# A change to a kernel

A Trainium2 kernel in Tile for eight cores. Each change is traced through the code before it is run; then its result is given, and at the end why.

## The inputs

From the reference program:

~~~python
kernel_name = 'mk_perceiver_d1_seqx_r8_58e566'
~~~

The reference program's inputs, by name, type and shape, before any split over the cores:

~~~text
x: bfloat16 [32, 64, 256]
ctx_2048: bfloat16 [32, 1601, 256]
L0_xattn_wq: bfloat16 [256, 256]
L0_xattn_bq: bfloat16 [256]
L0_xattn_wkv: bfloat16 [512, 256]
L0_xattn_bkv: bfloat16 [512]
L0_xattn_wp: bfloat16 [256, 256]
L0_xattn_bp: bfloat16 [256]
L0_attn_x_proj_w: bfloat16 [160, 256]
L0_attn_dt_proj_w: bfloat16 [256, 128]
L0_attn_dt_proj_b: bfloat16 [256]
L0_attn_A_log: bfloat16 [256, 16]
L0_attn_D_param: bfloat16 [256]
L0_ffn_gate_w: bfloat16 [64, 256]
L0_ffn_w_gate: bfloat16 [64, 96, 256]
L0_ffn_w_up: bfloat16 [64, 96, 256]
L0_ffn_w_down: bfloat16 [64, 256, 96]
~~~

## The kernel

This version passes the check below.

~~~python
import numpy as np
import ml_dtypes
import concourse.bass as bass
import concourse.tile as tile
from concourse import mybir
BF = mybir.dt.bfloat16
F32 = mybir.dt.float32
AF = mybir.ActivationFunctionType
OP = mybir.AluOpType
AX = mybir.AxisListType
PSUM = bass.MemoryType.PSUM
MAGIC = 12582912.0
KEYS = 1601
KT = 13
def input_shard_spec():
    return {
        "x": (("core_a", "core_b", "hbm"), None, None),
        "ctx_2048": (("core_a", "core_b", "hbm"), None, None),
    }
def _consts():
    p = np.arange(128)
    ident = np.eye(128)
    mask4 = ((p[:, None] // 16) % 4 == np.arange(4)[None, :])
    red = (p[:, None] % 8 == np.arange(8)[None, :])
    tri = (p[:, None] < p[None, :])
    c = np.concatenate([ident, mask4, red, tri], axis=1).astype(np.float32)
    return c.astype(ml_dtypes.bfloat16)
def kernel(tc, ins, outs):
    nc = tc.nc
    P = {k.replace("L0_", ""): v for k, v in ins.items()}
    out = outs[0]
    from contextlib import ExitStack
    from itertools import chain, zip_longest
    def zip_gens(*gens):
        for _ in zip_longest(*gens):
            yield
    es = ExitStack()
    with es:
        ec = es.enter_context
        cp = ec(tc.tile_pool(name="const", bufs=1))
        wp_ = ec(tc.tile_pool(name="work", bufs=2))
        lp = ec(tc.tile_pool(name="late", bufs=2))
        att_es = ec(ExitStack())
        atp = att_es.enter_context(tc.tile_pool(name="att", bufs=1))
        sp = ec(tc.tile_pool(name="spsum", bufs=2, space=PSUM))
        mp = ec(tc.tile_pool(name="mpsum", bufs=2, space=PSUM))
        ap_ = ec(tc.tile_pool(name="apsum", bufs=2, space=PSUM))
        def misc(shape, dt=F32):
            return mp.tile(shape, dt, name="misc", tag="misc")
        nc.scalar.preload_act_table_set("natural_log_exp_and_others")
        eps = cp.tile([128, 1], F32, name="eps")
        nc.gpsimd.memset(eps[:], 1e-5)
        mhalf = cp.tile([128, 1], F32, name="mhalf")
        nc.gpsimd.memset(mhalf[:], -0.5)
        x_t = cp.tile([128, 2, 256], BF, name="x_t")
        for p in range(2):
            nc.sync.dma_start(x_t[:, p, :], P["x"][2 * p : 2 * p + 2].rearrange("b l d -> (b l) d"))
        wq_n = cp.tile([128, 2, 256], BF, name="wq_n")
        nc.sync.dma_start(wq_n[:], P["xattn_wq"].rearrange("(t p) d -> p t d", p=128))
        cst_d = nc.inline_tensor(_consts(), name="cst_tab")
        cst = cp.tile([128, 268], BF, name="cst")
        nc.sync.dma_start(cst[:], cst_d[:, :])
        ident = cst[:, 0:128]
        red = cst[:, 132:140]
        tri = cst[:, 140:268]
        mask4 = cp.tile([128, 4], F32, name="mask4")
        nc.vector.tensor_copy(mask4[:], cst[:, 128:132])
        lastk = cp.tile([4, 256], BF, name="lastk")
        nc.sync.dma_start(lastk[:], P["ctx_2048"][:, 1600, :])
        wkvT = cp.tile([128, 2, 512], BF, name="wkvT")
        nc.sync.dma_start_transpose(wkvT[:], P["xattn_wkv"][:, :])
        cT = []
        def load_ctx(b):
            cT.append(atp.tile([128, 2, 1616], BF, name=f"cT{b}", tag="cT", bufs=3))
            nc.sync.dma_start_transpose(cT[b][:, :, 0:1600], P["ctx_2048"][b, 0:1600, :])
        for b in range(3):
            load_ctx(b)
        wp_n = cp.tile([128, 2, 256], BF, name="wp_n")
        nc.gpsimd.dma_start(wp_n[:], P["xattn_wp"].rearrange("(t p) d -> p t d", p=128))
        col = cp.tile([128, 4, 2], BF, name="col")
        with nc.allow_non_contiguous_dma("small vectors"):
            nc.gpsimd.dma_start(col[:, 0, :], P["xattn_bq"].rearrange("(t p) -> p t", p=128))
            nc.gpsimd.dma_start(col[:, 1, :], P["attn_dt_proj_b"].rearrange("(t p) -> p t", p=128))
            nc.gpsimd.dma_start(col[:, 2, :], P["attn_D_param"].rearrange("(t p) -> p t", p=128))
        colf = cp.tile([128, 4, 2], F32, name="colf")
        nc.vector.tensor_copy(colf[:, 0:3, :], col[:, 0:3, :])
        bv_b = cp.tile([128, 256], BF, name="bv_b")
        nc.gpsimd.dma_start(bv_b[:], P["xattn_bkv"][256:512].partition_broadcast(128))
        bp_b = cp.tile([128, 256], BF, name="bp_b")
        nc.gpsimd.dma_start(bp_b[:], P["xattn_bp"][0:256].partition_broadcast(128))
        alog = cp.tile([128, 2, 16], BF, name="alog")
        nc.gpsimd.dma_start(alog[:], P["attn_A_log"].rearrange("(t p) n -> p t n", p=128))
        xpT = cp.tile([128, 2, 160], BF, name="xpT")
        nc.sync.dma_start_transpose(xpT[:], P["attn_x_proj_w"][:, :])
        dtpT = cp.tile([128, 1, 256], BF, name="dtpT")
        nc.sync.dma_start_transpose(dtpT[:], P["attn_dt_proj_w"][:, :])
        gwT = cp.tile([128, 2, 64], BF, name="gwT")
        nc.sync.dma_start_transpose(gwT[:], P["ffn_gate_w"][:, :])
        wgT = cp.tile([128, 2, 6144], BF, name="wgT")
        wuT = cp.tile([128, 2, 6144], BF, name="wuT")
        wdT = cp.tile([128, 2, 48, 128], BF, name="wdT")
        wg_f = P["ffn_w_gate"].rearrange("e f d -> (e f) d")
        wu_f = P["ffn_w_up"].rearrange("e f d -> (e f) d")
        def load_wd(t):
            wdN = cp.tile([128, 64, 96], BF, name="wdN", tag="wdN")
            nc.gpsimd.dma_start(wdN[:], P["ffn_w_down"][:, t * 128 : (t + 1) * 128, :].rearrange("e d f -> d e f"))
            return wdN
        wdN = load_wd(0)
        for s in range(4):
            if s == 2:
                nc.sync.dma_start_transpose(wdT[:, 0], wdN[:].rearrange("d e f -> d (e f)"))
                wdN = load_wd(1)
            nc.sync.dma_start_transpose(wgT[:, :, s * 1536 : (s + 1) * 1536], wg_f[s * 1536 : (s + 1) * 1536, :])
            nc.sync.dma_start_transpose(wuT[:, :, s * 1536 : (s + 1) * 1536], wu_f[s * 1536 : (s + 1) * 1536, :])
        nc.sync.dma_start_transpose(wdT[:, 1], wdN[:].rearrange("d e f -> d (e f)"))
        def ln_stats(src, name, r=slice(0, 128)):
            st = wp_.tile([128, 6], F32, name=f"st_{name}", tag="st")
            mv = wp_.tile([128, 2], F32, name=f"mv_{name}", tag="mv")
            nc.vector.bn_stats(st[r], src)
            nc.vector.bn_aggr(mv[r], st[r])
            return mv
        def ln_rstd(mv, r=slice(0, 128), on_act=True):
            if on_act:
                nc.scalar.activation(mv[r, 1:2], mv[r, 1:2], AF.Ln, bias=eps[r])
                nc.scalar.activation(mv[r, 1:2], mv[r, 1:2], AF.Exp, scale=-0.5)
            else:
                nc.gpsimd.tensor_tensor(mv[r, 1:2], mv[r, 1:2], eps[r], OP.add)
                nc.gpsimd.tensor_tensor(mv[r, 1:2], mv[r, 1:2], mhalf[r], OP.pow)
        def quant(src, name, dq, perm=False, r=slice(0, 128)):
            am = wp_.tile([128, 1], F32, name=f"am_{name}", tag="am")
            nc.vector.tensor_reduce(am[r], src, AX.X, OP.max, apply_absolute_value=True)
            s = wp_.tile([128, 1], F32, name=f"s_{name}", tag="qs")
            nc.vector.tensor_scalar(s[r], am[r], 1.0 / 127.0, 1e-8, OP.mult, OP.max)
            inv = wp_.tile([128, 1], F32, name=f"inv_{name}", tag="qinv")
            nc.vector.reciprocal(inv[r], s[r])
            y = wp_.tile([128, 256], F32, name=f"y_{name}", tag="qy")
            nc.vector.tensor_scalar(y[r], src, inv[r], MAGIC, OP.mult, OP.add)
            nc.vector.tensor_scalar(y[r], y[r], MAGIC + 127.0, MAGIC - 127.0, OP.min, OP.max)
            q = wp_.tile([128, 256], BF, name=f"q_{name}", tag="qq")
            if perm:
                nc.vector.tensor_scalar(
                    q[:].rearrange("p (h a d) -> p h a d", h=2, d=16), y[:].rearrange("p (a h d) -> p h a d", h=2, d=16),
                    MAGIC, s[:], OP.subtract, OP.mult,
                )
            elif dq:
                nc.vector.tensor_scalar(q[r], y[r], MAGIC, s[r], OP.subtract, OP.mult)
            else:
                nc.vector.tensor_scalar(q[r], y[r], MAGIC, None, OP.subtract)
            return q, s
        def transpose2(src, dst, r=slice(0, 128)):
            n = r.stop - r.start
            ps = misc([128, 2, n], BF)
            for t in range(2):
                nc.tensor.transpose(ps[:, t, :], src[r, t * 128 : (t + 1) * 128], ident[r, r])
            nc.vector.tensor_copy(dst, ps[:])
        xdT = cp.tile([128, 2, 256], BF, name="xdT")
        wqT = cp.tile([128, 2, 256], BF, name="wqT")
        wpT = cp.tile([128, 2, 256], BF, name="wpT")
        qbd = atp.tile([128, 2, 4, 4, 64], BF, name="qbd")
        def x_side(p):
            mv = ln_stats(x_t[:, p, :], f"x{p}")
            yield
            ln_rstd(mv)
            xn = wp_.tile([128, 256], F32, name="xn", tag="xn")
            nc.vector.tensor_scalar(xn[:], x_t[:, p, :], mv[:, 0:1], mv[:, 1:2], OP.subtract, OP.mult)
            yield
            q, _ = quant(xn[:], f"x{p}", True)
            yield
            transpose2(q, xdT[:, :, p * 128 : (p + 1) * 128])
            yield
        def w_side(src, dst, name, perm):
            for p in range(2):
                q, _ = quant(src[:, p, :], f"{name}{p}", True, perm=perm)
                yield
                transpose2(q, dst[:, :, p * 128 : (p + 1) * 128])
                yield
        bqm = cp.tile([128, 2, 4], F32, name="bqm")
        for t in range(2):
            nc.gpsimd.tensor_tensor(bqm[:, t, :], mask4[:], colf[:, 0, t : t + 1].to_broadcast([128, 4]), OP.mult)
        def q_side(p):
            for t in range(2):
                ps = misc([128, 128])
                for k in range(2):
                    nc.tensor.matmul(
                        ps[:], wqT[:, k, t * 128 : (t + 1) * 128], xdT[:, k, p * 128 : (p + 1) * 128], start=(k == 0), stop=(k == 1)
                    )
                for h in range(4):
                    o_ = qbd[:, t, 2 * p : 2 * p + 2, h, :]
                    i_ = ps[:].rearrange("p (b q) -> p b q", b=2)
                    if t == 1 and p == 0:
                        nc.scalar.activation(o_, i_, AF.Identity, scale=mask4[:, h : h + 1], bias=bqm[:, t, h : h + 1])
                    else:
                        nc.vector.tensor_scalar(o_, i_, colf[:, 0, t : t + 1], mask4[:, h : h + 1], OP.add, OP.mult)
                yield
        lastTs = cp.tile([128, 2, 4], BF, name="lastTs")
        def last_keys():
            lastT = misc([128, 2, 4], BF)
            for t in range(2):
                nc.tensor.transpose(lastT[:, t, :], lastk[:, t * 128 : (t + 1) * 128], ident[0:4, 0:4])
            nc.vector.tensor_copy(lastTs[:], lastT[:])
            for b in range(3):
                nc.vector.tensor_copy(cT[b][:, :, 1600:1601], lastTs[:, :, b : b + 1])
        def run(*gens):
            for g in gens:
                for _ in g:
                    pass
        asel = cp.tile([128, 2, 16, 16, 8], BF, name="asel")
        diagD = cp.tile([128, 2, 128], BF, name="diagD")
        rsel = cp.tile([128, 16, 16, 8], BF, name="rsel")
        xbc = cp.tile([128, 2, 2, 16, 8], BF, name="xbc")
        x1 = [cp.tile([128, 256], F32, name=f"x1_{p}") for p in range(2)]
        x2 = x1
        def scan_consts():
            for p in range(2):
                nc.gpsimd.tensor_tensor(x1[p][:], x_t[:, p, :], bp_b[:], OP.add)
            aneg = cp.tile([128, 2, 16], F32, name="aneg")
            nc.scalar.activation(aneg[:], alog[:], AF.Exp)
            anb = cp.tile([128, 2, 16], BF, name="anb")
            nc.gpsimd.tensor_scalar(anb[:], aneg[:], -1.0, None, OP.mult)
            for t in range(2):
                nc.gpsimd.tensor_tensor(
                    asel[:, t],
                    ident.rearrange("p (g j) -> p g j", j=8).unsqueeze(2).to_broadcast([128, 16, 16, 8]),
                    anb[:, t, :].unsqueeze(1).unsqueeze(3).to_broadcast([128, 16, 16, 8]),
                    OP.mult,
                )
            nc.gpsimd.tensor_copy(rsel[:], ident.rearrange("p (g j) -> p g j", j=8).unsqueeze(2).to_broadcast([128, 16, 16, 8]))
            for k in range(2):
                nc.gpsimd.tensor_copy(
                    xbc[:, k], xpT[:, k, 128:160].rearrange("p (i n) -> p i n", i=2).unsqueeze(3).to_broadcast([128, 2, 16, 8])
                )
            for t in range(2):
                nc.gpsimd.tensor_scalar(diagD[:, t, :], ident, colf[:, 2, t : t + 1], None, OP.mult)
        vt = [atp.tile([128, KT, 16, 17], BF, name=f"vt{i}") for i in range(2)]
        kts = [atp.tile([128, 2, KEYS], BF, name=f"kts{i}") for i in range(2)]
        for i in range(2):
            nc.gpsimd.memset(vt[i][:, :, :, 16:17], 1.0)
        def evac(dst, src, act):
            if act:
                nc.scalar.copy(dst, src)
            else:
                nc.vector.tensor_copy(dst, src)
        def kproj(b, c0, t, act=False):
            n = min(512, KEYS - c0)
            ps = misc([128, 512])
            for k in range(2):
                nc.tensor.matmul(
                    ps[:, :n], wkvT[:, k, t * 128 : (t + 1) * 128], cT[b][:, k, c0 : c0 + n], start=(k == 0), stop=(k == 1)
                )
            evac(kts[b % 2][:, t, c0 : c0 + n], ps[:, :n], act)
        def vproj(b, k0, act=False):
            v_ = vt[b % 2]
            ps = misc([128, 2, 256])
            nk = min(2, KT - k0)
            for i in range(nk):
                kn = min(128, KEYS - (k0 + i) * 128)
                for k in range(2):
                    nc.tensor.matmul(
                        ps[:kn, i, :], cT[b][:, k, (k0 + i) * 128 : (k0 + i) * 128 + kn], wkvT[:, k, 256:512], start=(k == 0), stop=(k == 1)
                    )
            if nk == 2:
                evac(v_[:, k0 : k0 + 2, :, 0:16], ps[:].rearrange("p i (h d) -> p i h d", d=16), act)
            else:
                nc.vector.tensor_copy(v_[:kn, k0, :, 0:16], ps[:kn, 0, :].rearrange("p (h d) -> p h d", d=16))
        def kv_units(b):
            u = []
            for c in range(4):
                u += [(kproj, b, c * 512, 0), (kproj, b, c * 512, 1), (vproj, b, 4 * c)]
                if c < 3:
                    u.append((vproj, b, 4 * c + 2))
            return u
        def scores(i):
            b, k = divmod(i, KT)
            kt_ = kts[b % 2]
            kn = min(128, KEYS - k * 128)
            s = sp.tile([128, 2, 2, 256], F32, name="s", tag="s")
            for t in range(2):
                for r in range(2):
                    nc.tensor.matmul(
                        s[:kn, r, t, :],
                        kt_[64 * r : 64 * r + 64, t, k * 128 : k * 128 + kn],
                        qbd[64 * r : 64 * r + 64, t, b].rearrange("p h q -> p (h q)"),
                        start=True, stop=True, tile_position=(64 * r, 0),
                    )
            return s
        def weights(i, s):
            kn = min(128, KEYS - (i % KT) * 128)
            e = atp.tile([128, 2, 2, 256], BF, name="e", tag="e", bufs=3)
            nc.scalar.activation(e[:kn], s[:kn], AF.Exp, scale=0.25)
            return e
        def values(i, e, o_ps):
            b, k = divmod(i, KT)
            kn = min(128, KEYS - k * 128)
            for hp in range(8):
                t, r, h2 = hp // 4, (hp % 4) // 2, hp % 2
                nc.tensor.matmul(
                    o_ps[:, hp, :],
                    e[:kn, r, t, h2 * 128 : h2 * 128 + 128],
                    vt[b % 2][:kn, k, 2 * hp : 2 * hp + 2, :].rearrange("p h d -> p (h d)"),
                    start=(k == 0 and hp == 0), stop=(k == KT - 1), skip_group_check=True,
                )
        o_tok = [cp.tile([128, 2, 8, 16], F32, name=f"o_tok{p}") for p in range(2)]
        def normalize(b, o_ps):
            j = b % 2
            rec = wp_.tile([128, 8], F32, name="rec", tag="rec")
            for h2 in range(2):
                r = slice(64 * h2, 64 * h2 + 64)
                nc.vector.reciprocal(rec[r], o_ps[r, :, 16 + 17 * h2])
                nc.vector.tensor_tensor(
                    o_tok[b // 2][64 * j : 64 * j + 64, h2], o_ps[r, :, 17 * h2 : 17 * h2 + 16],
                    rec[r].unsqueeze(2).to_broadcast([64, 8, 16]), OP.mult,
                )
        def post_attn(p, r):
            o = o_tok[p]
            nc.gpsimd.tensor_tensor(o[r], o[r], bv_b[r].rearrange("p (a h d) -> p h a d", h=2, d=16), OP.add)
            q, s = quant(o[r].rearrange("p a h d -> p (a h d)"), f"o{p}_{r.start}", False, r=r)
            yield
            yield
            yield
            oT = wp_.tile([128, 2, 128], BF, name="oT", tag="oT")
            transpose2(q, oT[:, :, r], r)
            yield
            ps = misc([128, 256])
            for k in range(2):
                nc.tensor.matmul(ps[r], oT[:, k, r], wpT[:, k, :], start=(k == 0), stop=(k == 1))
            nc.vector.scalar_tensor_tensor(x1[p][r], ps[r], s[r], x1[p][r], OP.mult, OP.add)
            yield
        def mamba(p, r, tail=False):
            n = r.stop - r.start
            ng = 512 // n
            nm = f"{p}_{r.start}"
            mv = ln_stats(x1[p][r], f"m{nm}", r)
            yield
            ln_rstd(mv, r, on_act=not tail)
            xm = wp_.tile([128, 256], BF, name="xm", tag="xm")
            nc.vector.tensor_scalar(xm[r], x1[p][r], mv[r, 0:1], mv[r, 1:2], OP.subtract, OP.mult)
            yield
            yield
            xmT = wp_.tile([128, 2, n], BF, name="xmT", tag="xmT")
            transpose2(xm, xmT[:], r)
            yield
            dl = misc([128, 3, n])
            for k in range(2):
                nc.tensor.matmul(dl[:, 0, :], xpT[:, k, 0:128], xmT[:, k, :], start=(k == 0), stop=(k == 1))
            for i in range(2):
                for k in range(2):
                    nc.tensor.matmul(dl[:, 1 + i, :], xbc[:, k, i].rearrange("p n j -> p (n j)"), xmT[:, k, :], start=(k == 0), stop=(k == 1))
            bcs = wp_.tile([128, 3, n], BF, name="bcs", tag="bcs")
            nc.vector.tensor_copy(bcs[:], dl[:])
            yield
            dtp = misc([128, 2, n])
            for t in range(2):
                nc.tensor.matmul(dtp[:, t, :], dtpT[:, 0, t * 128 : (t + 1) * 128], bcs[:, 0, :], start=True, stop=True)
            z = wp_.tile([128, 2, n], F32, name="z", tag="z")
            for t in range(2):
                nc.vector.tensor_scalar(z[:, t, :], dtp[:, t, :], colf[:, 1, t : t + 1], None, OP.add)
            za = wp_.tile([128, 2, n], F32, name="za", tag="za")
            nc.vector.scalar_tensor_tensor(za[:], z[:], -1.0, z[:], OP.mult, OP.min)
            yield
            if tail:
                nc.scalar.preload_act_table_set("natural_log_exp_and_others")
            nc.scalar.activation(za[:], za[:], AF.Exp)
            nc.scalar.activation(za[:], za[:], AF.Ln, bias=1.0)
            dt_ = wp_.tile([128, 2, n], BF, name="dt", tag="dt")
            nc.vector.scalar_tensor_tensor(dt_[:], z[:], 0.0, za[:], OP.max, OP.add)
            dtx = wp_.tile([128, 2, n], BF, name="dtx", tag="dtx")
            nc.vector.tensor_tensor(dtx[:], dt_[:], xmT[:], OP.mult)
            yield
            y_ps = ap_.tile([128, 512], F32, name="y_ps", tag="acc")
            for t in range(2):
                nc.tensor.matmul(y_ps[r, t * 128 : (t + 1) * 128], xmT[:, t, :], diagD[:, t, :], start=(t == 0), stop=False, skip_group_check=True)
            pend = None
            for t in range(2):
                for c in range(16 // (2 * ng)):
                    ab = lp.tile([128, 2 * ng, n], F32, name="ab", tag="ab")
                    bx = lp.tile([128, 2 * ng, n], BF, name="bx", tag="bx")
                    for i in range(2):
                        g0 = (c * 2 + i) * ng
                        sl = slice(i * ng, (i + 1) * ng)
                        da = misc([128, ng, n])
                        for g in range(ng):
                            nc.tensor.matmul(da[:, g, :], asel[:, t, g0 + g].rearrange("p n j -> p (n j)"), dt_[:, t, :], start=True, stop=True)
                        nc.scalar.activation(ab[:, sl, :], da[:], AF.Exp)
                        dx = misc([128, ng, n])
                        for g in range(ng):
                            nc.tensor.matmul(dx[:, g, :], rsel[:, g0 + g].rearrange("p n j -> p (n j)"), dtx[:, t, :], start=True, stop=True)
                        nc.vector.tensor_tensor(bx[:, sl, :], dx[:], bcs[:, 1, :].unsqueeze(1).to_broadcast([128, ng, n]), OP.mult)
                        yield
                    nc.gpsimd.memset(ab[:].rearrange("p g (b l) -> p g b l", l=64)[:, :, :, 0:1], 0.0)
                    hs = lp.tile([128, 2 * ng, n], BF, name="hs", tag="hs")
                    nc.vector.tensor_tensor_scan(
                        hs[:].rearrange("p g l -> p (g l)"), ab[:].rearrange("p g l -> p (g l)"), bx[:].rearrange("p g l -> p (g l)"), 0.0, OP.mult, OP.add
                    )
                    hc = hs
                    (nc.vector if tail else nc.gpsimd).tensor_tensor(hc[:], hs[:], bcs[:, 2, :].unsqueeze(1).to_broadcast([128, 2 * ng, n]), OP.mult)
                    if pend is not None:
                        pend()
                    def emit_y(t=t, c=c, hc=hc):
                        for g in range(2 * ng):
                            c0 = t * 128 + (c * 2 * ng + g) * 8
                            nc.tensor.matmul(y_ps[r, c0 : c0 + 8], hc[:, g, :], red, start=False, stop=(c0 == 248), skip_group_check=True)
                    pend = emit_y
                    yield
            for _ in range(1 if tail else 4):
                yield
            pend()
            nc.vector.tensor_tensor(x2[p][r], x1[p][r], y_ps[r, 0:256], OP.add)
            yield
        fin = cp.tile([128, 2, 256], BF, name="fin")
        w_d = nc.dram_tensor("w_rows", [2, 64, 128], BF)
        wreps = {}
        def router(p, tail=False):
            mv = ln_stats(x2[p][:], f"f{p}")
            yield
            ln_rstd(mv, on_act=not tail)
            x3 = wp_.tile([128, 256], BF, name="x3", tag="x3")
            nc.vector.tensor_scalar(x3[:], x2[p][:], mv[:, 0:1], mv[:, 1:2], OP.subtract, OP.mult)
            yield
            x3T = cp.tile([128, 2, 128], BF, name=f"x3T{p}")
            transpose2(x3, x3T[:])
            yield
            lg = misc([128, 64])
            for k in range(2):
                nc.tensor.matmul(lg[:], x3T[:, k, :], gwT[:, k, :], start=(k == 0), stop=(k == 1))
            ls = wp_.tile([128, 64], F32, name="ls", tag="ls")
            nc.vector.tensor_copy(ls[:], lg[:])
            m8 = wp_.tile([128, 8], F32, name="m8", tag="m8")
            nc.vector.max(m8[:], ls[:])
            nm = wp_.tile([128, 1], F32, name="nm", tag="nm")
            nc.vector.tensor_scalar(nm[:], m8[:, 0:1], -1.0, None, OP.mult)
            rep = wp_.tile([128, 64], F32, name="rep", tag="rep")
            nc.vector.match_replace(rep[:], m8[:], ls[:], -3.0e38)
            mk = wp_.tile([128, 64], F32, name="mk", tag="mk")
            nc.vector.tensor_tensor(mk[:], rep[:], ls[:], OP.not_equal)
            yield
            ex = wp_.tile([128, 64], F32, name="ex", tag="ex")
            es_ = wp_.tile([128, 1], F32, name="es", tag="es")
            if tail:
                nc.scalar.preload_act_table_set("natural_log_exp_and_others")
            nc.scalar.activation(ex[:], ls[:], AF.Exp, bias=nm[:], accum_out=es_[:])
            rs = wp_.tile([128, 1], F32, name="rs", tag="rs")
            nc.vector.reciprocal(rs[:], es_[:])
            w = wp_.tile([128, 64], BF, name="w", tag="w")
            nc.vector.scalar_tensor_tensor(w[:], ex[:], rs[:], mk[:], OP.mult, OP.mult)
            yield
            wps = misc([64, 128], BF)
            nc.tensor.transpose(wps[:], w[:], ident)
            wT = wp_.tile([64, 128], BF, name="wT", tag="wT")
            nc.vector.tensor_copy(wT[:], wps[:])
            nc.sync.dma_start(w_d[p], wT[:])
            wrep = cp.tile([128, 16, 3, 128], BF, name=f"wrep{p}", tag="wdN")
            rows = w_d[p].rearrange("(m k) t -> k m t", k=4)
            for c in range(3):
                cut = 96 - 32 * c
                for k, q0, q1 in ((c, 0, cut), (c + 1, cut, 128)):
                    nc.sync.dma_start(wrep[q0:q1, :, c, :], rows[k].partition_broadcast(q1 - q0))
            wreps[p] = (x3T, wrep[:].rearrange("p m c t -> p (m c) t"))
            yield
        def moe(p):
            x3T, wrep = wreps[p]
            acc = ap_.tile([128, 512], F32, name="acc", tag="acc")
            pend = None
            for c in range(12):
                gu = sp.tile([128, 2, 4, 128], F32, name="gu", tag="s")
                for i in range(4):
                    f0 = (c * 4 + i) * 128
                    for m, wt in enumerate((wgT, wuT)):
                        for k in range(2):
                            nc.tensor.matmul(gu[:, m, i, :], wt[:, k, f0 : f0 + 128], x3T[:, k, :], start=(k == 0), stop=(k == 1))
                    if i == 1:
                        yield
                sg = ep.tile([128, 4, 128], BF, name="sg", tag="sg")
                nc.scalar.activation(sg[:], gu[:, 0], AF.Silu)
                h1 = ep.tile([128, 4, 128], BF, name="h1", tag="h1")
                nc.vector.tensor_tensor(h1[:], gu[:, 1], sg[:], OP.mult)
                h2 = ep.tile([128, 4, 128], BF, name="h2", tag="h2")
                nc.vector.tensor_tensor(h2[:], h1[:], wrep[:, 4 * c : 4 * c + 4, :], OP.mult)
                if pend is not None:
                    pend()
                def down(c=c, h2=h2):
                    for i in range(4):
                        f = c * 4 + i
                        nc.tensor.matmul(acc[:, 0:256], h2[:, i, :], wdT[:, :, f, :], start=(f == 0), stop=(f == 47))
                pend = down
                yield
            pend()
            nc.vector.tensor_tensor(fin[:, p, :], acc[:, 0:256], x2[p][:], OP.add)
            yield
        lo, hi = slice(0, 64), slice(64, 128)
        last_keys()
        kv0 = [u + (n % 2 == 0,) for n, u in enumerate(kv_units(0))]
        xs, ws = x_side(0), w_side(wq_n, wqT, "wq", False)
        for n, _ in enumerate(zip_gens(xs, ws)):
            if 1 <= n < 4:
                kv0[n - 1][0](*kv0[n - 1][1:3], *kv0[n - 1][3:])
        run(q_side(0))
        scan_consts()
        active = [chain(x_side(1), q_side(1), w_side(wp_n, wpT, "wp", True))]
        def adv():
            for g in list(active):
                if next(g, 0) == 0:
                    active.remove(g)
        total = 4 * KT
        sc = {}
        with tc.manual_schedule(engines={mybir.EngineType.PE, mybir.EngineType.Activation}):
            sc[0] = scores(0)
            o_ps = None
            pending = kv0[3:]
            late_units = []
            for i in range(total):
                b, k = divmod(i, KT)
                if k == 0:
                    o_ps = ap_.tile([128, 8, 34], F32, name="o_ps", tag="acc")
                    nxt = [u + (n % 4 == 3,) for n, u in enumerate(kv_units(b + 1))] if b < 3 else []
                if i + 1 < total:
                    sc[i + 1] = scores(i + 1)
                e = weights(i, sc.pop(i))
                todo = nxt[len(nxt) * k // KT : len(nxt) * (k + 1) // KT]
                if pending:
                    late_units += todo
                    todo, pending = pending[:2], pending[2:]
                elif late_units:
                    todo = todo + late_units[:1]
                    late_units = late_units[1:]
                for u in todo:
                    u[0](*u[1:])
                adv()
                values(i, e, o_ps)
                if i == KT - 1:
                    load_ctx(3)
                    nc.vector.tensor_copy(cT[3][:, :, 1600:1601], lastTs[:, :, 3:4])
                if k == KT - 1 and b < 3:
                    normalize(b, o_ps)
                    p, r = b // 2, (lo, hi)[b % 2]
                    active.append(chain(post_attn(p, r), mamba(p, r), router(0) if b == 1 else ()))
            normalize(3, o_ps)
            while len(active) > 1:
                adv()
            att_es.close()
            ep = ec(tc.tile_pool(name="moe", bufs=3, reuse_waits="tile"))
            m0 = moe(0)
            active += [m0, chain(post_attn(1, hi), mamba(1, hi, True), router(1, True))]
            while active:
                adv()
            run(moe(1))
        every = ep.tile([128, 8, 512], BF, name="every", bufs=1)
        with tc.collective(replica_groups=[list(range(8))], shared_outs=[every[:]], sems=1) as cc:
            (recv,) = cc.sems
            inc = cc.remote_dma_broadcast_einops(every[:], fin[:].rearrange("p t d -> p (t d)"), remote_sem=recv, repeat="R p f -> S p R f")
            cc.wait_inc(recv, inc, acquire=[every[:]])
        of = out.rearrange("(r t b) l d -> r t (b l) d", r=8, t=2)
        for t in range(2):
            nc.sync.dma_start(of[:, t].rearrange("r p d -> p r d"), every[:, :, t * 256 : (t + 1) * 256])
~~~

## The check

Each version is built for the chip and then run in the instruction-level simulator with its race detector on. The run must end, and the outputs must be finite and agree with the reference within bounds. A version can fail by a data race, a semaphore race, a deadlock, NaN or inf, wrong values, a read of memory that it has not written, or a refusal by the build. The simulator fills memory that was never written with NaN and refuses most reads of bytes that still belong to an earlier tile. Tile gives a tile its slot at its first write; tiles of one tag take their slots in the order in which the code first writes them, while other ready work may be reordered; a deadlock over slots is found when the kernel is built.

## Change 1, to the kernel above

~~~diff
--- before.py
+++ after.py
@@ -315,8 +315,6 @@
             nc.gpsimd.tensor_tensor(o[r], o[r], bv_b[r].rearrange("p (a h d) -> p h a d", h=2, d=16), OP.add)
             q, s = quant(o[r].rearrange("p a h d -> p (a h d)"), f"o{p}_{r.start}", False, r=r)
             yield
-            yield
-            yield
             oT = wp_.tile([128, 2, 128], BF, name="oT", tag="oT")
             transpose2(q, oT[:, :, r], r)
             yield
@@ -334,7 +332,6 @@
             ln_rstd(mv, r, on_act=not tail)
             xm = wp_.tile([128, 256], BF, name="xm", tag="xm")
             nc.vector.tensor_scalar(xm[r], x1[p][r], mv[r, 0:1], mv[r, 1:2], OP.subtract, OP.mult)
-            yield
             yield
             xmT = wp_.tile([128, 2, n], BF, name="xmT", tag="xmT")
             transpose2(xm, xmT[:], r)
@@ -392,7 +389,7 @@
                         hs[:].rearrange("p g l -> p (g l)"), ab[:].rearrange("p g l -> p (g l)"), bx[:].rearrange("p g l -> p (g l)"), 0.0, OP.mult, OP.add
                     )
                     hc = hs
-                    (nc.vector if tail else nc.gpsimd).tensor_tensor(hc[:], hs[:], bcs[:, 2, :].unsqueeze(1).to_broadcast([128, 2 * ng, n]), OP.mult)
+                    (nc.vector if (t == 1 and c == 16 // (2 * ng) - 1) else nc.gpsimd).tensor_tensor(hc[:], hs[:], bcs[:, 2, :].unsqueeze(1).to_broadcast([128, 2 * ng, n]), OP.mult)
                     if pend is not None:
                         pend()
                     def emit_y(t=t, c=c, hc=hc):
@@ -401,8 +398,7 @@
                             nc.tensor.matmul(y_ps[r, c0 : c0 + 8], hc[:, g, :], red, start=False, stop=(c0 == 248), skip_group_check=True)
                     pend = emit_y
                     yield
-            for _ in range(1 if tail else 4):
-                yield
+            yield
             pend()
             nc.vector.tensor_tensor(x2[p][r], x1[p][r], y_ps[r, 0:256], OP.add)
             yield
@@ -450,13 +446,15 @@
             nc.sync.dma_start(w_d[p], wT[:])
             wrep = cp.tile([128, 16, 3, 128], BF, name=f"wrep{p}", tag="wdN")
             rows = w_d[p].rearrange("(m k) t -> k m t", k=4)
-            for c in range(3):
-                cut = 96 - 32 * c
-                for k, q0, q1 in ((c, 0, cut), (c + 1, cut, 128)):
-                    nc.sync.dma_start(wrep[q0:q1, :, c, :], rows[k].partition_broadcast(q1 - q0))
+            for m in (0, 2, 4, 10) if tail else (0, 4):
+                m1 = min(16, m + 2 if m < 4 else m + 6) if tail else (4 if m == 0 else 16)
+                for c in range(3):
+                    cut = 96 - 32 * c
+                    for k, q0, q1 in ((c, 0, cut), (c + 1, cut, 128)):
+                        nc.sync.dma_start(wrep[q0:q1, m:m1, c, :], rows[k, m:m1].partition_broadcast(q1 - q0))
             wreps[p] = (x3T, wrep[:].rearrange("p m c t -> p (m c) t"))
             yield
-        def moe(p):
+        def moe(p, mul):
             x3T, wrep = wreps[p]
             acc = ap_.tile([128, 512], F32, name="acc", tag="acc")
             pend = None
@@ -471,10 +469,10 @@
                         yield
                 sg = ep.tile([128, 4, 128], BF, name="sg", tag="sg")
                 nc.scalar.activation(sg[:], gu[:, 0], AF.Silu)
-                h1 = ep.tile([128, 4, 128], BF, name="h1", tag="h1")
+                h1 = ep.tile([128, 4, 128], BF, name="h1", tag="h1", bufs=8)
                 nc.vector.tensor_tensor(h1[:], gu[:, 1], sg[:], OP.mult)
                 h2 = ep.tile([128, 4, 128], BF, name="h2", tag="h2")
-                nc.vector.tensor_tensor(h2[:], h1[:], wrep[:, 4 * c : 4 * c + 4, :], OP.mult)
+                mul.tensor_tensor(h2[:], h1[:], wrep[:, 4 * c : 4 * c + 4, :], OP.mult)
                 if pend is not None:
                     pend()
                 def down(c=c, h2=h2):
@@ -486,13 +484,13 @@
             pend()
             nc.vector.tensor_tensor(fin[:, p, :], acc[:, 0:256], x2[p][:], OP.add)
             yield
-        lo, hi = slice(0, 64), slice(64, 128)
+        full = slice(0, 128)
         last_keys()
-        kv0 = [u + (n % 2 == 0,) for n, u in enumerate(kv_units(0))]
+        kv0 = kv_units(0)
         xs, ws = x_side(0), w_side(wq_n, wqT, "wq", False)
         for n, _ in enumerate(zip_gens(xs, ws)):
-            if 1 <= n < 4:
-                kv0[n - 1][0](*kv0[n - 1][1:3], *kv0[n - 1][3:])
+            for u in kv0[2 * n - 2 : 2 * n] if 1 <= n <= 3 else ():
+                u[0](*u[1:], True)
         run(q_side(0))
         scan_consts()
         active = [chain(x_side(1), q_side(1), w_side(wp_n, wpT, "wp", True))]
@@ -501,11 +499,10 @@
                 if next(g, 0) == 0:
                     active.remove(g)
         total = 4 * KT
-        sc = {}
         with tc.manual_schedule(engines={mybir.EngineType.PE, mybir.EngineType.Activation}):
-            sc[0] = scores(0)
+            sc = {0: scores(0)}
             o_ps = None
-            pending = kv0[3:]
+            pending = [u + (n % 2 == 0,) for n, u in enumerate(kv0[6:])]
             late_units = []
             for i in range(total):
                 b, k = divmod(i, KT)
@@ -524,25 +521,28 @@
                     late_units = late_units[1:]
                 for u in todo:
                     u[0](*u[1:])
-                adv()
+                if i < 2 * KT or i % 2 or b == 3:
+                    adv()
                 values(i, e, o_ps)
                 if i == KT - 1:
                     load_ctx(3)
                     nc.vector.tensor_copy(cT[3][:, :, 1600:1601], lastTs[:, :, 3:4])
                 if k == KT - 1 and b < 3:
                     normalize(b, o_ps)
-                    p, r = b // 2, (lo, hi)[b % 2]
-                    active.append(chain(post_attn(p, r), mamba(p, r), router(0) if b == 1 else ()))
+                    if b == 1:
+                        active.append(chain(post_attn(0, full), mamba(0, full), router(0)))
             normalize(3, o_ps)
-            while len(active) > 1:
-                adv()
-            att_es.close()
-            ep = ec(tc.tile_pool(name="moe", bufs=3, reuse_waits="tile"))
-            m0 = moe(0)
-            active += [m0, chain(post_attn(1, hi), mamba(1, hi, True), router(1, True))]
             while active:
                 adv()
-            run(moe(1))
+        att_es.close()
+        ep = ec(tc.tile_pool(name="moe", bufs=3, reuse_waits="tile"))
+        with tc.manual_schedule(engines={mybir.EngineType.Activation}):
+            m0 = moe(0, nc.gpsimd)
+            c1 = chain(post_attn(1, full), mamba(1, full, True))
+            for _ in range(8):
+                next(m0)
+                next(c1)
+            run(c1, m0, router(1, True), moe(1, nc.vector))
         every = ep.tile([128, 8, 512], BF, name="every", bufs=1)
         with tc.collective(replica_groups=[list(range(8))], shared_outs=[every[:]], sems=1) as cc:
             (recv,) = cc.sems
~~~

### Trace

**Step 1. Hunks in order.**
- `post_attn`: two bare yields removed. `mamba`: one yield removed after `xm`.
- `hc` multiply: Vector only for the last chunk, otherwise GpSimd, on `hs` and `bcs` (SBUF).
- One yield now stands before the last `pend()`.
- `wrep` DMAs split over `m` into pieces; source `rows[k, m:m1]`, slot tag `wdN`.
- `moe(p, mul)`: engine of `h2` chosen; `h1` gets `bufs=8`.
- Prologue: six units of `kv0` issued instead of three, all with `act=True`.
- Main loop: `pending` is `kv0[6:]`; `adv()` is skipped on even `i` when `b == 2`.
- One 128-row chain per pair replaces two 64-row chains.
- Tail: `att_es.close()` and `ep` leave the PE-manual region; only Activation is manual there; new order `run(c1, m0, router(1, True), moe(1, nc.vector))`.

**Step 2. Prologue units.** `x_side` and `w_side` each yield four times, so `n` is 0..3. n=1 issues `kv0[0:2]`, n=2 `[2:4]`, n=3 `[4:6]`: kproj 0 (t=0,1), vproj 0 and 2, kproj 512 (t=0,1). The call `u[0](*u[1:], True)` binds `act` in both functions. `last_keys()` comes earlier, and the first `scores(0)` comes after `run(q_side(0))`. Fifteen units minus six leaves nine: two per trip for four trips, one at i=4.

Are the keys in time? `scores(i+1)` first needs chunk 1024 at i=7; it is issued at i=1. Chunk 1536 (key tile 12) is needed at i=11 and is issued at i=3. V tiles 4..7 come at i=0, 8..11 at i=2, tile 12 at i=4. Every write precedes its read in the text.

**Step 3. Late units and `cT`.** During i=0..4, 15*5//13 = 5 units of batch 1 are deferred, then drained one per trip at i=5..9. `scores(13)`, traced at i=12, needs units 0 and 1, which go out at i=5 and 6. `load_ctx(3)` at i=12 reuses the slot of `cT[0]`, whose last reader was traced at i=4. Column 1600 of `cT[3]` is copied right after it. The order holds.

**Step 4. Chain timing.** The first chain has 4+2+4 = 10 yields and `adv()` runs every trip up to i=25, so `qbd` for batches 2 and 3 and `wpT` are complete well before i=25. The pair-0 chain is appended at i=25, after `normalize(0)` and `normalize(1)` filled both halves of `o_tok[0]`. Pair 1 starts only after `normalize(3)`. Rows read at full width are therefore all written.

**Step 5. Accumulator slots, tag "acc", two banks.** `o_ps` 0,1,2,3 take A,B,A,B. Batch 2 has `adv()` at i=27,29,...,37, six calls; batch 3 has thirteen. The chain has nine yields before `y_ps`, so its first write is the tenth call, at i=42. By then `o_ps` 3 (first written at i=39) holds B and `normalize(2)` at i=38 has released A. `y_ps` takes A. Could PE in manual order stand before a release that needs a later PE instruction? No: A's last reader is `normalize(2)`, fed only by earlier matmuls. `while active: adv()` finishes mamba and router 0 before the tail opens its `acc` and second `y_ps`; two slots serve those two.

**Step 6. Mamba at n=128.** `ng` = 4, two chunks per t. `ab` is 8×128 fp32, the same 1024 elements as 16×64. `da` and `dx` are 4×128 fp32 = 2048 B, one bank. `dl` is 1536 B, `dtp` 1024 B. The scan crosses two batches in each group: the memset with `l=64` zeroes column 0 of both, so state resets at each batch. `c0 = t*128 + (c*8+g)*8` runs 0..120, then 128..248, covering 256 columns, with `stop` at 248. The first diagonal matmul has `start` at t=0 and now writes all four quadrants; the second finds cleared bits and overwrites other columns. The Trainium skill's PSUM page states that clearing covers bank times written quadrants, which fits this.

**Step 7. `hc` on GpSimd.** Inputs and output are SBUF, so its lack of PSUM access does not matter. The in-place multiply precedes `emit_y`, and Tile supplies the waits. Pair 0 already used GpSimd for this operation.

**Step 8. `wrep`.** Tail pieces: 0-2, 2-4, 4-10, 10-16; otherwise 0-4, 4-16. Each covers m exactly once. Partition cuts 96, 64, 32 are unchanged. Each read of `w_d[p]` lies inside the preceding whole write, so splitting removes no producer. `wrep1` shares the one `wdN` slot with `wrep0`: `run` finishes `m0`, whose last read is chunk 11, before `router(1, True)`. No read of the old tile is traced after the new write.

**Step 9. Tail order.** Eight `next` calls take m0 through four chunks and c1 to its eighth yield. Activation then runs c1's Exp/Ln before Silu of chunk 4. Does c1 need anything from later MoE chunks? Its operands are `x1`, constants and misc tiles only. `down(3)` is deferred past c1, holding one `h2` of three slots; chunk 4's `h2` finds another free. `gu` tiles 0..3 are all evacuated by Silu and `h1` multiplies already traced. No cycle appears. `mul` on GpSimd reads `h1` and `wrep`, both SBUF bf16; `gu[:, 1]` stays with Vector. `moe(1)` is lazy, so `wreps[1]` exists when its body starts.

**Step 10. Space.** The widened work tags grow: `xmT` 256, `bcs` 384, `z` and `za` 512 each, `dt` and `dtx` 256 each; 2176 times two slots = 4352 B. The sum needs bytes, rounding small tiles to 32.
- const: `wgT`, `wuT`, `wdT`, `wdN` 86016, the rest 32128: 118144.
- work: 10176×2 = 20352. late: 8192×2 = 16384.
- att: `cT` 19392, `vt` 14144, `kts` 12864, `qbd` 4096, `e` 6144: 56640.

Total 211520 against about 208 KiB; about 1,300 B remain. The SBUF page gives the usable size as about 208 KiB, so any further builder reserve is not visible here. In the tail, `ep` takes 3+8+3+8 = 22 KiB in place of 56640 B, which fits.

**Step 11. Weighing.** No printed line gives a missing producer, an illegal operand or a slot cycle. The riskiest new access is the full-width read of `o_tok` and `x1` by one chain, closed by both `normalize` calls preceding `post_attn`. The narrow remaining doubt is the SBUF total, which fits by about 1,300 B on the printed tiles. A pass is the forecast.

Verdict before the run: it passes the check (chance of passing: 81 in 100).

### Result

The version passed the check.

## Why change 1 passed

A near version read memory that it had not written, or went out of bounds:

~~~text
concourse.bass_interp.WorkerFailure: Worker process crashed during simulation: 1 (exit code 1), 2 (exit code 1), 3 (exit code 1), 4 (exit code 1), 5 (exit code 1), 6 (exit code 1), 7 (exit code 1), 8 (exit code 1)
Worker 1 raised RuntimeError: Attempt to read data for sbuf tensor vt0_190 (id: 43) accessed memory that's partially uninitialized
(The other workers' errors are in this exception's `raised`, and on stderr.)
~~~

From that version to this one:

~~~diff
--- before.py
+++ after.py
@@ -490,6 +490,6 @@
         xs, ws = x_side(0), w_side(wq_n, wqT, "wq", False)
         for n, _ in enumerate(zip_gens(xs, ws)):
-            if n >= 1 and n - 1 < 6:
-                kv0[n - 1][0](*kv0[n - 1][1:], True)
+            for u in kv0[2 * n - 2 : 2 * n] if 1 <= n <= 3 else ():
+                u[0](*u[1:], True)
         run(q_side(0))
         scan_consts()
@@ -503,5 +503,5 @@
             sc = {0: scores(0)}
             o_ps = None
-            pending = [u + (n % 2 == 0,) for n, u in enumerate(kv0[n + 1 if n < 5 else 6 :])]
+            pending = [u + (n % 2 == 0,) for n, u in enumerate(kv0[6:])]
             late_units = []
             for i in range(total):
~~~

The easiest break is the hand-over of batch 0's projection units from the prologue to the main loop. `zip_gens(xs, ws)` yields four times, so `n` runs 0 to 3. `kv0[2 * n - 2 : 2 * n]` issues units 0 to 5, and `kv0[6:]` carries on at unit 6: all fifteen are issued, and each V tile is written before its `values` read.

The near version issued one unit per trip, `kv0[n - 1]` for n = 1, 2, 3, which is units 0 to 2. Its tail, `kv0[n + 1 if n < 5 else 6 :]`, used the loop's last `n`, because Python evaluates the outermost iterable of a comprehension in the enclosing scope. It was therefore `kv0[4:]`. Unit 3, `(vproj, b, 2)`, was never issued, so tiles 2 and 3 of `vt[0]` held only the ones column set by `memset(vt[i][:, :, :, 16:17], 1.0)`. The message's "partially uninitialized" read of `vt0_190` fits that; the reader is likely the batch 0 `values` matmul at k = 2, since the message names no instruction.

The deciding rule, that issued writes must cover all the bytes that a matmul operand reads, comes from the check and the message; the missing index comes from the code.

On a chip. No chip run of this version is shown, and a pass in the simulator leaves that open.

The trace in hindsight. The forecast was right. Step 2 decided it: six units in the prologue, nine left, no gap at unit 6, with each issue trip counted correctly.

Step 9 is false where it says of `c1` "Its operands are `x1`, constants and misc tiles only": the chain also reads `o_tok[1]`, work and late tiles, and `y_ps` of tag `acc`. Its conclusion stands, because `o_tok[1]` is complete after `normalize(3)` and step 5 counts two `acc` slots for the two users.

Step 10's sum recounts to 211520 B, leaving about 1,300 B; the builder reserve it left open is settled by the build accepting the kernel.

Step 11 ranked the full-width `o_tok` read as riskiest; the near run broke at the unit hand-over instead.

To carry over. When a change splits a list of producer units between a prologue loop and a later slice, write out the indices each part issues, using the loop variable's real last value, and check that they join with no gap before the first read.
